# A change to a kernel

A Trainium2 kernel in raw Bass. Each change is traced through the code before it is run; then its result is given, and at the end why.

## The inputs

From the reference program:

~~~python
kernel_name = 'mk_vit_tower_d1_tok_img768_r4_48a25b'
~~~

The reference program's inputs, by name, type and shape:

~~~text
x: float32 [64, 3, 96, 96]
L0_tok_conv_w: float32 [192, 3, 16, 16]
L0_tok_conv_b: float32 [192]
L0_tok_pos_table: float32 [1024, 192]
L0_attn_Wq: float32 [192, 192]
L0_attn_Wk: float32 [192, 192]
L0_attn_bk: float32 [192]
L0_attn_Wv: float32 [192, 192]
L0_attn_bv: float32 [192]
L0_attn_gq: float32 [192]
L0_attn_gk: float32 [192]
L0_attn_Wo: float32 [192, 192]
L0_attn_bo: float32 [192]
L0_ffn_Ws: float32 [192, 9]
L0_ffn_bs: float32 [9]
L0_ffn_W1: float32 [9, 192, 768]
L0_ffn_b1: float32 [9, 768]
L0_ffn_W2: float32 [9, 768, 192]
L0_ffn_b2: float32 [9, 192]
~~~

## The kernel

This version passes the check below. Parts that the changes do not touch are left out, as marked.

~~~python
from contextlib import ExitStack
import concourse.bass as bass
from concourse import mybir
F32 = mybir.dt.float32
I32 = mybir.dt.int32
ALU = mybir.AluOpType
ACT = mybir.ActivationFunctionType
AX = mybir.AxisListType
P = 128
IMAGES, CHANNELS, SIDE = 64, 3, 96
PATCH = 16
GRID = SIDE // PATCH
SEQ = GRID * GRID
TOKENS = IMAGES * SEQ
TILES = TOKENS // P
D = 192
DB = D - P
PIXELS = CHANNELS * PATCH * PATCH
KC = PIXELS // P
HEADS, HD = 12, 16
HEADS_A = P // HD
TRIPLE = 3
# ... lines 23 to 29 stand in the diff
WCOLS = DFF + FH
EXPERTS = 9
EPS = 1e-5
HALF = P // 2
HALVES = (TOKENS + (EXPERTS - 1) * (HALF - 1)) // HALF
GROUPS = (HALVES + 1) // 2
SPLIT = (EXPERTS - 1) // 2
WHOLE = GROUPS - SPLIT
ROW = D + 2
ROW_PARTS = ((0, 2), (2, 8), (8, TILES))
BASES_FIRST = 12
FOUR = 4
FOURS = IMAGES // FOUR
FT = FOUR * SEQ
KEYS = SEQ // 2
KW = TRIPLE * KEYS
MB = 2 * FOUR
NP = 2 * MB
NS = NP * SEQ
NK = 2 * FOUR * P
XT_AT, PROJECT_AT, QKT_AT = 1, 2, 3
SPREAD_AT, SCORE_AT, WEIGH_AT = 5, 6, 7
WO_AT, XN2_AT, ROUTE_AT = 8, 9, 10
UP_AT, DOWN_AT = 17, 18
# ... lines 54 to 60 stand in the diff
ZERO_AT = 9
RING = 4
ROWS_RING = 8
TE = TILES * EXPERTS
POS_TABLE_SIDE = 32
CONSTS = {}
_at = 0
for _name, _n in (("ident", P), ("before", P), ("ones", P), ("first", EXPERTS), ("thresholds", TILES),
                  ("groups", GROUPS), ("keep", TE), ("heads_a", HEADS_A), ("heads_b", HEADS - HEADS_A),
                  ("parity", 2)):
    CONSTS[_name] = (_at, _at + _n)
    _at += _n
NCONST = _at
def at_step(s, first, count):
    return s - first if 0 <= s - first < count else None
def done_by(s, first, count):
    return max(0, min(s - first + 1, count))
# ... lines 78 to 81 left out
def placed(table, s, place):
    found = [t for t, at in table.items() if at == (s, place)]
    return found[0] if found else None
def placed_before(table, s, place=0):
    return len([t for t, at in table.items() if at < (s, place)])
TURNED = {}
for _s in range(STEPS):
    for _kind, _t in (("x", at_step(_s, XT_AT, TILES)), ("qk", at_step(_s, QKT_AT, TILES)),
                      ("y", placed(XN2_PLACE, _s, 0)), ("y", placed(XN2_PLACE, _s, 1))):
        if _t is not None:
            TURNED[_kind, _t] = len(TURNED) + 1
def vit_kernel(nc, patches, conv_w, conv_b, pos, w_qkv, w_o, gq, gk, w_router, w1, w1_rest, w2, b2, consts, ids, out):
# ... lines 94 to 96 left out
    with ExitStack() as ctx:
        def sb(name, cols, dt=F32):
            return ctx.enter_context(nc.sbuf_tensor(name, [P, cols], dt))
        def sem(name):
            return ctx.enter_context(nc.semaphore(name))
        def psum(name, banks=1):
            return ctx.enter_context(nc.psum_tensor(name, [P, banks * 512], F32))
        conv_bank, turn_bank, qk_bank, vo_bank = (psum(n) for n in ("conv_bank", "turn_bank", "qk_bank", "vo_bank"))
        score_banks = psum("score_banks", 2)
        up_banks = psum("up_banks", 2)
        def half(banks, g):
            return banks[:, g * 512:(g + 1) * 512]
        W1 = sb("W1", WCOLS)
        B1T = sb("B1T", EXPERTS * FC)
        B1R = [sb(f"B1R{i}", FC) for i in range(RING)]
        B1 = sb("B1", P)
        W2 = sb("W2", EXPERTS * FC * D)
        B2 = sb("B2", EXPERTS * D)
        H = sb("H", TILES * D)
# ... lines 116 to 122 stand in the diff
        KEEP1 = sb("KEEP1", TILES)
        SHARE = sb("SHARE", TILES)
        SLOT = sb("SLOT", TILES, I32)
        IDS = sb("IDS", TILES, I32)
        SLOT_ROWS = sb("SLOT_ROWS", 2 * GROUPS)
        GROUP_EXPERT = sb("GROUP_EXPERT", WHOLE + 2 * SPLIT, I32)
        THRESHOLDS = sb("THRESHOLDS", TILES)
        XN2 = sb("XN2", TILES * ROW)
        XN2T = sb("XN2T", TILES * 2 * P)
        HT = [sb(f"HT{i}", DFF) for i in range(2)]
        RT = sb("RT", 7 * TE)
        ZERO = sb("ZERO", ROW)
        def const(name, rows=P):
            a, b = CONSTS[name]
            return CST[0:rows, a:b]
# ... lines 138 to 145 left out
        PT = [cut(KC * P) for _ in range(2)]
        CW = cut(KC * D)
        WQKV = [cut(3 * D) for _ in range(2)]
        XN = [cut(D) for _ in range(2)]
        QKN = [cut(4 * P) for _ in range(2)]
# ... lines 151 to 153 left out
        VS = [cut(FOUR * TRIPLES * DB) for _ in range(2)]
        KR = [cut(NK) for _ in range(2)]
# ... lines 156 to 162 left out
        HTR = HT + [cut(DFF) for _ in range(2)]
        HB = [cut(DFF) for _ in range(2)]
# ... lines 165 to 171 left out
        GAIN = sb("GAIN", 4)
        HM = sb("HM", TRIPLE)
        PM = sb("PM", TRIPLE)
        PM2 = sb("PM2", TRIPLE)
        GM = sb("GM", 2 * TRIPLE)
        STH = sb("STH", 6)
        STH2 = sb("STH2", 6)
        STQK = sb("STQK", 12)
        MVH = [sb(f"MVH{i}", 2) for i in range(2)]
        MVH2 = [sb(f"MVH2{i}", 2) for i in range(2)]
        MVQK = [sb(f"MVQK{i}", 4) for i in range(2)]
# ... lines 183 to 193 left out
        LOG_COL = MB * SEQ
        def xn2_row(t):
            return XN2[:, t * ROW:(t + 1) * ROW]
        def xn2_turned(t):
            return XN2T[:, t * 2 * P:(t + 1) * 2 * P]
        def logits_of(t):
            s = ROUTE_PLACE[t][0]
            return half(score_banks, s % 2 if s >= LATE_AT else 0)[:, LOG_COL:LOG_COL + EXPERTS]
        def common_bank(t):
            return half(score_banks, t % 2) if t + DOWN_AT >= LATE_AT else half(up_banks, 0)
        def qk_of(t):
            return half(up_banks, 1) if t % 2 and t + PROJECT_AT < UP_AT else qk_bank
        def up_weights(n, h):
            return WUP[2 * (n - WHOLE) + h]
        def half_expert(n, h):
            at = WHOLE + 2 * (n - WHOLE) + h
            return GROUP_EXPERT[0:1, at:at + 1]
# ... lines 211 to 217 left out
        mixer_w_in = sem("mixer_w_in")
# ... lines 219 to 234 left out
        taken = sem("taken")
# ... lines 236 to 250 left out
        s_shifted = sem("s_shifted")
# ... lines 252 to 264 left out
        ffn_t_done = sem("ffn_t_done")
        ffn_xt = sem("ffn_xt")
        f1_done = sem("f1_done")
        gelu_done = sem("gelu_done")
        b1_in = sem("b1_in")
        b1_turned = sem("b1_turned")
        b1_ready = sem("b1_ready")
        w1_in = [sem(f"w1_in{i}") for i in range(RING)]
        b1_copied = sem("b1_copied")
        up_w_in = [sem(f"up_w_in{i}") for i in range(SPLIT)]
        down_w_copied = sem("down_w_copied")
        split_up_done = sem("split_up_done")
        split_biased = sem("split_biased")
# ... lines 278 to 283 stand in the diff
        log_exp = sem("log_exp")
        chosen = sem("chosen")
        ranks_done = sem("ranks_done")
        slots_ready = sem("slots_ready")
        groups_ready = sem("groups_ready")
        zeroed = sem("zeroed")
        packed_zeroed = sem("packed_zeroed")
        scattered = sem("scattered")
        xr_in = [sem(f"xr_in{i}") for i in range(ROWS_RING)]
        rows_tagged = sem("rows_tagged")
        slot_rows_in = sem("slot_rows_in")
        y_scaled = sem("y_scaled")
        y_added = [sem(f"y_added{i}") for i in range(RING)]
# ... lines 297 to 302 left out
        def _(sp):
            def load_rows(part):
                t0, t1 = ROW_PARTS[part]
                sp.dma_start(H[:, t0 * D:t1 * D], pos[:, t0 * D:t1 * D]).then_inc(pos_in[part], 16)
# ... lines 307 to 312 left out
            for rows, n in ((slice(0, P), P), (slice(P, D + 1), DB + 1)):
                w = WQKV[rows.start // P][0:n]
                sp.dma_start(w[:, 0:D], w_qkv[rows, 0:D]).then_inc(qkv_w_in, 16)
                sp.dma_start(w[:, D:D + P], w_qkv[rows, D + DB:2 * D]).then_inc(qkv_w_in, 16)
                sp.dma_start(w[:, D + P:2 * D], w_qkv[rows, D:D + DB]).then_inc(qkv_w_in, 16)
                sp.dma_start(w[:, 2 * D:3 * D], w_qkv[rows, 2 * D:3 * D]).then_inc(qkv_w_in, 16)
# ... lines 319 to 325 left out
            def load_v2(q):
# ... lines 327 to 333 left out
                for part in range(2):
                    for copy in range(TRIPLE):
                        row = part * DB + copy * KEYS
                        sp.dma_start(V2[q % 2][row:row + KEYS, :].rearrange("p (n d) -> p n d", n=FOUR),
                                     v_by_image[part * KEYS:(part + 1) * KEYS, q * FOUR:(q + 1) * FOUR, :]).then_inc(v2_in[q % 2], 16)
            def load_up(dst, e, landed):
                sp.dma_start(dst[:, 0:DFF], w1[:, bass.ds(e * DFF, DFF)]).then_inc(landed, 16)
                for g in range(2):
                    sp.dma_start(dst[g * DB:g * DB + DB, DFF:WCOLS],
                                 w1_rest[0:DB, bass.ds(e * DFF + g * FH, FH)]).then_inc(landed, 16)
            def load_down(e, landed):
                cols = slice(e * FC * D, (e + 1) * FC * D)
                sp.dma_start(W2[:, cols], w2[:, cols]).then_inc(landed, 16)
            def load_gains():
                sp.wait_ge(cleared, CLEARED)
                for j, g in enumerate((gq, gk)):
                    for t in range(TRIPLES):
                        b, c = t % 2, t // 2
                        sp.dma_start(GAIN[b * DB:b * DB + TW, 2 * j + c:2 * j + c + 1], g[t * TW:(t + 1) * TW]).then_inc(gains_in, 16)
            def load_mixer():
                for t in range(TRIPLES):
                    b, c = t % 2, t // 2
# ... lines 356 to 362 stand in the diff
            for s in range(STEPS):
                if s == 3:
                    load_rows(2)
                    load_gains()
                if s == 6:
                    load_mixer()
                if 2 <= s < TILES:
                    load_patch(s)
                kv, k2, ke = at_step(s, PROJECT_AT + 2, TILES), at_step(s, SPREAD_AT + 2, FOURS), at_step(s, 9, EXPERTS)
                if kv is not None:
                    store_v(kv)
                if k2 is not None:
                    load_v2(k2)
# ... lines 376 to 378 left out
                elif ke is not None:
# ... lines 380 to 394 left out
            def load_half_up(n, h):
                if n == WHOLE and h == 0:
                    sp.wait_ge(groups_ready, 2)
                    sp.wait_ge(kr_ready, FOURS)
                elif n == WHOLE + 2 and h == 0:
# ... lines 400 to 439 left out
        def _(pe):
            ident = const("ident")
            def conv(t):
# ... lines 443 to 449 left out
                for c in range(KC):
                    last = pe.matmul(conv_bank[:, 0:D], PT[t % 2][:, c * P:c * P + P], CW[:, c * D:c * D + D],
                                     start=c == 0, stop=c == KC - 1)
                last.then_inc(conv_done, 1)
            def transpose_tile(src, dst):
                pe.transpose(dst[:, 0:P], src[:, 0:P], ident)
                return pe.transpose(dst[0:DB, P:2 * P], src[:, P:D], ident)
            def turn_bank_free(kind, t):
                if TURNED[kind, t] > 1:
                    pe.wait_ge(taken, TURNED[kind, t] - 1)
# ... lines 460 to 465 left out
            def transpose_qk(t):
                pe.wait_ge(qk_normed, t + 1)
                turn_bank_free("qk", t)
                for j in range(4):
                    last = pe.transpose(turn_bank[:, j * P:j * P + P], QKN[t % 2][:, j * P:j * P + P], ident)
                last.then_inc(turned, 1)
# ... lines 472 to 475 left out
            def project(t):
                s = t + PROJECT_AT
                pe.wait_ge(taken, TURNED["x", t])
# ... lines 479 to 483 left out
                x, qk = XT[t % 2], qk_of(t)
                pe.matmul(qk[:, 0:2 * D], x[:, 0:P], WQKV[0][:, 0:2 * D], start=True, stop=False)
                pe.matmul(qk[:, 0:2 * D], x[0:DB + 1, P:2 * P], WQKV[1][0:DB + 1, 0:2 * D], start=False, stop=True).then_inc(qk_done, 1)
                if t >= 1:
                    pe.wait_ge(v_copied, t)
                if done_by(s - 1, WEIGH_AT, FOURS):
                    pe.wait_ge(o_copied, done_by(s - 1, WEIGH_AT, FOURS))
                pe.matmul(vo_bank[:, 0:D], x[:, 0:P], WQKV[0][:, 2 * D:3 * D], start=True, stop=False)
                pe.matmul(vo_bank[:, 0:D], x[0:DB + 1, P:2 * P], WQKV[1][0:DB + 1, 2 * D:3 * D], start=False, stop=True).then_inc(v_done, 1)
            def scores(q):
                pe.wait_ge(kr_ready, q + 1)
                if q >= 1:
# ... lines 496 to 501 stand in the diff
                        to = (n * 2 + c) * SEQ
                        m = c * FOUR + n
                        for b in range(2):
                            rows = slice(b * DB, b * DB + TW)
                            image = c * TOKENS + q * FT + n * SEQ
                            for part in range(2):
                                at = m * P + part * DB
                                last = pe.matmul(half(score_banks, b)[part * DB:part * DB + keys, to:to + SEQ],
                                                 KR[q % 2][rows, at:at + keys], QK[rows, image:image + SEQ], start=True, stop=True)
                last.then_inc(scores_done, 1)
            def weigh_v(q):
                s = q + WEIGH_AT
                pe.wait_ge(vs_ready, q + 1)
                pe.wait_ge(v_copied, done_by(s, PROJECT_AT, TILES))
                if q >= 1:
                    pe.wait_ge(o_copied, q)
                width = DB if q == 0 else TW
                for c in range(2):
                    for n in range(FOUR):
                        for b in range(2):
                            at = (n * TRIPLES + 2 * c + b) * DB
                            m = b * MB + n * 2 + c
                            col = O_COL + c * FT + n * SEQ
                            last = pe.matmul(vo_bank[b * DB:b * DB + width, col:col + SEQ], VS[q % 2][:, at:at + width],
                                             PR[q % 2][:, m * SEQ:(m + 1) * SEQ], start=True, stop=True)
                last.then_inc(pv_done, 1)
            def project_o(t):
                pe.wait_ge(o_copied, fours_for(t))
                if t == 0:
                    pe.wait_ge(mixer_w_in, 16 * 9)
                pe.wait_ge(h_added, done_by(WO_PLACE[t][0], 0, TILES))
                if t >= 1:
                    pe.wait_ge(h2_added, t)
                a, b = (QK[:, c * TOKENS + t * P:c * TOKENS + (t + 1) * P] for c in range(2))
                pe.matmul(conv_bank[:, 0:D], a[0:OROWS], WO[0:OROWS, 0:D], start=True, stop=False)
                pe.matmul(conv_bank[:, 0:D], b[0:OROWS + 1], WO[0:OROWS + 1, D:2 * D], start=False, stop=True).then_inc(w_done, 1)
            def route(t):
                s = ROUTE_PLACE[t][0]
                pe.wait_ge(taken, TURNED["y", t])
                if t >= 1:
                    pe.wait_ge(log_copied, t)
                if done_by(s - 1, SCORE_AT, FOURS):
                    pe.wait_ge(s_shifted, done_by(s - 1, SCORE_AT, FOURS))
                if s >= LATE_AT:
                    pe.wait_ge(y_used, s - DOWN_AT - 1)
# ... lines 547 to 553 stand in the diff
                    if guard is not None and at == 0:
                        pe.wait_ge(gelu_done, 2 * guard + 1 + g)
                    pe.matmul(half(banks, g)[:, at:at + P], w[:, c * P:c * P + P], x[:, 0:P],
                              start=at == 0, stop=False, skip_group_check=True)
            def up_rest(x, w, banks):
                for c in range(FC // 2):
                    at = c * P
                    for g in range(2):
                        rows = slice(g * DB, g * DB + DB)
                        last = pe.matmul(half(banks, g)[:, at:at + P], w[rows, DFF + at:DFF + at + P], x[rows, P:2 * P],
                                         start=False, stop=True, skip_group_check=True)
                        if c == FC // 2 - 1:
                            last.then_inc(f1_done, 1)
            def down(n, h, expert, to):
                for c in range(FC):
                    if c % (FC // 2) == 0:
                        pe.wait_ge(gelu_done, 2 * n + 1 + c // (FC // 2))
                    last = pe.matmul(to[:, 0:D], h[:, c * P:c * P + P], W2[:, bass.ds((expert * FC + c) * D, D)],
                                     start=c == 0, stop=c == FC - 1)
                last.then_inc(y_done, 1)
            def common_up(t):
# ... lines 575 to 578 left out
                elif t + DOWN_AT <= LATE_AT:
                    pe.wait_ge(y_used, t)
                pe.wait_ge(taken, TURNED["y", t])
                up_wide(t, xn2_turned(t), W1, up_banks, t - 1 if t >= 1 else None)
                up_rest(xn2_turned(t), W1, up_banks)
            def common_down(t):
                if t + DOWN_AT >= LATE_AT:
                    pe.wait_ge(s_shifted, FOURS)
                    pe.wait_ge(log_copied, placed_before(ROUTE_PLACE, t + DOWN_AT, 2))
# ... lines 588 to 597 left out
            def group_banks(n):
                return score_banks if n % 2 else up_banks
            def transpose_group(n):
# ... lines 601 to 603 left out
                elif n == 1:
                    pe.wait_ge(groups_ready, 1)
                transpose_tile(XF[n % ROWS_RING], vo_bank if n % 2 else turn_bank).then_inc(ffn_t_done, 1)
            def mixer(s, place):
                kr, kw, ky = (placed(table, s, place) for table in (ROUTE_PLACE, WO_PLACE, XN2_PLACE))
                if kr is not None:
                    route(kr)
                if kw is not None:
                    project_o(kw)
                if ky is not None:
                    transpose_xn2(ky)
            for s in range(LATE_AT):
                kc, kx, kp, kq = (at_step(s, a, TILES) for a in (0, XT_AT, PROJECT_AT, QKT_AT))
                ks, kv = at_step(s, SCORE_AT, FOURS), at_step(s, WEIGH_AT, FOURS)
                kr, kw, ky = (placed(table, s, 0) for table in (ROUTE_PLACE, WO_PLACE, XN2_PLACE))
                ku, kd = at_step(s, UP_AT, TILES), at_step(s, DOWN_AT, TILES)
                if kc is not None:
# ... lines 621 to 627 stand in the diff
                if kp is not None:
                    project(kp)
                if kq is not None:
                    transpose_qk(kq)
                if kw is not None:
                    project_o(kw)
                if s == B1_AT:
                    pe.wait_ge(b1_in, 16)
                    pe.transpose(half(up_banks, 0)[:, 0:EXPERTS * FC], B1[0:EXPERTS * FC, :],
                                 ident[0:EXPERTS * FC, 0:EXPERTS * FC]).then_inc(b1_turned, 1)
                if ku is not None:
                    common_up(ku)
                if ks is not None:
# ... lines 641 to 668 left out
            def split_narrow(n):
# ... lines 670 to 676 left out
                for h in range(2):
                    for c in range(FC // 2):
                        at = c * P
                        for b in range(2):
                            for g in range(2):
                                rows = slice(g * DB, g * DB + DB)
                                pe.matmul(half(banks, g)[b * HALF:(b + 1) * HALF, at + h * HALF:at + (h + 1) * HALF],
                                          up_weights(n, h)[rows, DFF + at + b * HALF:DFF + at + (b + 1) * HALF],
                                          x[rows, P + h * HALF:P + (h + 1) * HALF],
                                          start=h == 0 and c == 0, stop=False, skip_group_check=True)
            def split_wide(n):
                banks, x = group_banks(n), XTF[n % RING]
                for h in range(2):
                    for c in range(FC):
                        g, at = c // (FC // 2), c % (FC // 2) * P
                        for b in range(2):
                            last = pe.matmul(half(banks, g)[b * HALF:(b + 1) * HALF, at + h * HALF:at + (h + 1) * HALF],
                                             up_weights(n, h)[:, c * P + b * HALF:c * P + (b + 1) * HALF], x[:, h * HALF:(h + 1) * HALF],
                                             start=False, stop=True, skip_group_check=True)
                last.then_inc(split_up_done, 1)
# ... lines 697 to 701 left out
            def split_down(n):
# ... lines 703 to 706 left out
                to = qk_bank if n % 2 else conv_bank
                for c in range(FC):
                    for h in range(2):
                        w = WDOWN[n - WHOLE][:, c * D:(c + 1) * D] if h else W2[:, bass.ds((expert * FC + c) * D, D)]
                        last = pe.matmul(to[h * HALF:(h + 1) * HALF, 0:D], HTR[n % RING][:, c * P + h * HALF:c * P + (h + 1) * HALF],
                                         w, start=c == 0, stop=c == FC - 1)
                last.then_inc(y_done, 1)
# ... lines 714 to 736 left out
        def _(act):
            def copy_xt(t):
                act.wait_ge(turned, TURNED["x", t])
                if t >= 2:
                    act.wait_ge(v_done, t - 1)
                act.activation(XT[t % 2][:, 0:P], turn_bank[:, 0:P], ACT.Copy)
                act.activation(XT[t % 2][0:DB, P:2 * P], turn_bank[0:DB, P:2 * P], ACT.Copy).then_inc(taken, 1)
            def copy_twice(dst, src):
                act.activation(dst[:, 0:P], src[:, 0:P], ACT.Copy)
                act.activation(dst[0:DB, P:2 * P], src[0:DB, P:2 * P], ACT.Copy)
                return act.activation(dst[DB:P, P:2 * P], src[0:DB, P:2 * P], ACT.Copy)
            def copy_xn2(t):
                act.wait_ge(turned, TURNED["y", t])
                copy_twice(xn2_turned(t), turn_bank).then_inc(taken, 1)
            def copy_v(t):
# ... lines 752 to 754 left out
                act.activation(VST[t % 2], vo_bank[:, 0:D], ACT.Copy).then_inc(v_copied, 1)
            def copy_qk(t):
                act.wait_ge(turned, TURNED["qk", t])
                qk = QK[:, :].rearrange("p (j n) -> p j n", j=4)
                act.activation(qk[:, :, t * P:(t + 1) * P], turn_bank[:, 0:4 * P].rearrange("p (j n) -> p j n", j=4),
                               ACT.Copy).then_inc(taken, 1)
            def copy_o(q):
                act.wait_ge(pv_done, q + 1)
                o = QK[0:OROWS, 0:2 * TOKENS].rearrange("p (c n) -> p c n", c=2)
                act.activation(o[:, :, q * FT:(q + 1) * FT],
                               vo_bank[0:OROWS, O_COL:O_COL + 2 * FT].rearrange("p (c n) -> p c n", c=2),
                               ACT.Copy).then_inc(o_copied, 1)
            def exp_scores(q):
                act.wait_ge(s_shifted, q + 1)
                act.activation(PR[q % 2][:, 0:NS], PR[q % 2][:, 0:NS], ACT.Exp, scale=HD ** -0.5).then_inc(exp_done, 1)
            def gelu(n, h, b1, banks, guard):
                for g in range(2):
                    act.wait_ge(f1_done, 2 * n + 1 + g)
                    if guard is not None and g == 0:
                        act.wait_ge(y_done, guard + 1)
                    for c in range(FC // 2):
                        to = g * FH + c * P
                        bias = g * (FC // 2) + c
# ... lines 778 to 783 stand in the diff
                ku = at_step(s, UP_AT, TILES)
                ky, ky1 = (placed(XN2_PLACE, s, place) for place in range(2))
                if s == RANKS_AT:
                    act.wait_ge(log_shifted, 1)
# ... lines 788 to 793 stand in the diff
                    copy_v(kp)
                if kq is not None:
                    copy_qk(kq)
                if s == B1_AT:
                    act.wait_ge(b1_turned, 1)
                    act.activation(B1T[:, :], half(up_banks, 0)[:, 0:EXPERTS * FC], ACT.Copy).then_inc(b1_ready, 1)
                if ku is not None:
                    gelu(ku, HT[ku % 2], B1T, up_banks, ku - 2 if ku >= 2 else None)
                if kv is not None:
                    copy_o(kv)
                if s < LATE_AT and ky is not None:
                    copy_xn2(ky)
                if ky1 is not None:
# ... lines 807 to 818 left out
            for pair in two_by_two(0):
                for n in range(pair[0] + 2, min(pair[0] + 4, GROUPS)):
                    copy_group(n)
                for n in pair:
                    if n >= WHOLE:
                        split_gelu(n)
                    else:
                        act.wait_ge(b1_copied, n + 1)
                        gelu(TILES + n, HTR[n % RING], B1R[n % RING], score_banks if n % 2 else up_banks,
                             TILES + n - RING if n >= RING else (TILES - 1 if n < 2 else None))
        @block.vector
        def _(dve):
            def norm(dst, src, mv, rstd):
                return dve.tensor_scalar(dst, src, mv[:, 0:1], rstd, ALU.subtract, ALU.mult)
            for par in range(2):
                dve.memset(XT[par][DB:DB + 1, P:2 * P], 1.0).then_inc(set_up, 1)
                dve.memset(QKN[par][:, 0:P + OROWS], 0.0).then_inc(cleared, 1)
# ... lines 836 to 842 stand in the diff
            def normalise_x(t):
                dve.wait_ge(h_rstd, t + 1)
                if t >= 2:
                    dve.wait_ge(turned, TURNED["x", t - 2])
                    dve.wait_ge(h_plus_xn, t - 1)
                norm(XN[t % 2], H[:, t * D:(t + 1) * D], MVH[t % 2], RSH[t % 2][:, 0:1]).then_inc(xn_ready, 1)
            def normalise_qk(t):
                dve.wait_ge(qk_rstd, t + 1)
                if t >= 2:
                    dve.wait_ge(turned, TURNED["qk", t - 2])
                bank = qk_of(t)
                for j in range(2):
                    padded = QKN[t % 2][:, 2 * j * P:2 * (j + 1) * P].rearrange("p (t w) -> p t w", t=TRIPLES)[:, :, 0:TW]
                    last = norm(padded, bank[:, j * D:j * D + D].rearrange("p (t w) -> p t w", t=TRIPLES),
                                MVQK[t % 2][:, 2 * j:2 * j + 2], RSQK[t % 2][:, j:j + 1])
                last.then_inc(qk_normed, 1)
            def add_conv(t):
# ... lines 860 to 863 left out
                dve.tensor_tensor(h, conv_bank[:, 0:D], h, ALU.add).then_inc(h_added, 1)
# ... lines 865 to 870 left out
            def stats_qk(t):
                dve.wait_ge(qk_done, t + 1)
                bank = qk_of(t)
                for j in range(2):
                    last = dve.bn_stats(STQK[:, 6 * j:6 * j + 6], bank[:, j * D:j * D + D])
                last.then_inc(qk_stats, 1)
                dve.wait_ge(qk_stats, t + 1)
                ride(dve)
                for j in range(2):
                    last = dve.bn_aggr(MVQK[t % 2][:, 2 * j:2 * j + 2], STQK[:, 6 * j:6 * j + 6])
                last.then_inc(qk_aggr, 1)
            def shift_scores(q):
# ... lines 883 to 885 left out
                scored = score_banks[:, :].rearrange("p (b n) -> p b n", b=2)[:, :, 0:NS // 2]
# ... lines 887 to 890 left out
                dve.tensor_tensor(PR[q % 2][:, :].rearrange("p (b m q) -> p b m q", b=2, q=SEQ), scored,
                                  top.unsqueeze(3).to_broadcast([P, 2, MB, SEQ]), ALU.subtract).then_inc(s_shifted, 1)
            def denominators(q):
# ... lines 894 to 903 left out
                dve.tensor_tensor(R2[q % 2][:, :].rearrange("p (m b h) -> p b m h", b=2, h=TRIPLE),
                                  RC[:, :].rearrange("p (b m) -> p b m", b=2).unsqueeze(3).to_broadcast(shape),
                                  PM[:, :].unsqueeze(1).unsqueeze(1).to_broadcast(shape), ALU.mult).then_inc(denom, 1)
            def make_masks():
# ... lines 908 to 910 left out
                dve.tensor_tensor(HM[:, :], heads[:, 0:TRIPLE], heads[:, DB // HD:DB // HD + TRIPLE], ALU.add).then_inc(masks, 1)
                edges = CONSTS["before"][0]
                def before_edges(first):
                    at = edges + first
                    return CST[:, at:at + KW].rearrange("p (h k) -> p h k", k=KEYS)[:, :, 0]
                for to, first in ((PM, 0), (PM2, DB)):
                    dve.tensor_tensor(to[:, :], before_edges(first + KEYS), before_edges(first), ALU.subtract).then_inc(masks, 1)
                dve.tensor_scalar(THRESHOLDS[:, :], const("thresholds"), float(HALF), None, ALU.add).then_inc(masks, 1)
                dve.wait_ge(masks, 4)
                dve.tensor_tensor(PM[:, :], PM[:, :], PM2[:, :], ALU.add).then_inc(masks, 1)
                for c in range(2):
                    last = dve.tensor_scalar(GM[:, c * TRIPLE:(c + 1) * TRIPLE], HM[:, :], GAIN[:, c:c + 1],
                                             GAIN[:, 2 + c:3 + c], ALU.mult, ALU.mult)
                last.then_inc(gains_ready, 1)
            def add_o(t):
                dve.wait_ge(h_plus_xn, t + 1)
                dve.wait_ge(w_done, t + 1)
                h = H[:, t * D:(t + 1) * D]
                dve.tensor_tensor(h, conv_bank[:, 0:D], h, ALU.add).then_inc(h2_added, 1)
                dve.wait_ge(h2_added, t + 1)
                ride(dve)
                dve.bn_stats(STH2[:, :], h).then_inc(h2_stats, 1)
                dve.wait_ge(h2_stats, t + 1)
                ride(dve)
                dve.bn_aggr(MVH2[t % 2][:, :], STH2[:, :]).then_inc(h2_aggr, 1)
# ... lines 936 to 944 stand in the diff
            def add_common(t):
                if t == 0:
                    dve.wait_ge(expert_w_in, 16 * EXPERTS)
                dve.wait_ge(y_done, t + 1)
                bank = common_bank(t)
                dve.tensor_tensor(COMMON[:, :, t * (D // 2):(t + 1) * (D // 2)],
                                  bank[:, 0:D].rearrange("p (g n) -> p g n", g=2),
                                  B2[:, 0:D].rearrange("p (g n) -> p g n", g=2), ALU.add).then_inc(y_used, 1)
            steps = [0]
            def then(ins):
                steps[0] += 1
                ins.then_inc(rt, 1)
                dve.wait_ge(rt, steps[0])
# ... lines 958 to 963 left out
            def over_e(ap):
                return ap.unsqueeze(2).to_broadcast([P, TILES, EXPERTS])
            def over_t(ap):
                return ap.unsqueeze(1).to_broadcast([P, TILES, EXPERTS])
# ... lines 968 to 974 left out
            def choose():
                dve.wait_ge(log_copied, TILES)
                then(dve.reduce_max(top, by_tile(LOG[:, :]), axis=AX.X))
                dve.tensor_tensor(by_tile(shifted), by_tile(LOG[:, :]), over_e(top), ALU.subtract).then_inc(log_shifted, 1)
                then(dve.tensor_tensor(by_tile(scratch), by_tile(LOG[:, :]), over_e(top), ALU.is_equal))
# ... lines 980 to 982 left out
            def shares():
# ... lines 984 to 989 left out
                rows = XN2[:, :].rearrange("p (t w) -> p t w", w=ROW)
                dve.tensor_copy(rows[:, :, D], SHARE[:, :])
                dve.tensor_copy(rows[:, :, D + 1].bitcast(I32), IDS[:, :]).then_inc(rows_tagged, 1)
            def kept():
                then(dve.reciprocal(inverse, prob))
                then(dve.tensor_tensor(inverse, prob, inverse, ALU.mult))
                then(dve.tensor_scalar(keep, prob, -1.0, 1.0, ALU.mult, ALU.add))
                then(dve.tensor_tensor(inverse, inverse, keep, ALU.subtract))
                then(dve.tensor_tensor(inverse, inverse, is0, ALU.mult))
                then(dve.tensor_tensor(KEEP1[:, :], keep, inverse, ALU.add))
            def slots():
                dve.wait_ge(ranks_done, 1)
                then(dve.tensor_copy(by_expert(counts), qk_bank[:, 0:TE].rearrange("p (t e) -> p e t", e=EXPERTS)))
                then(dve.tensor_tensor_scan(running, const("keep"), counts, 0.0, ALU.mult, ALU.add))
# ... lines 1004 to 1007 left out
                then(dve.tensor_tensor(by_expert(scratch), tokens.unsqueeze(2).to_broadcast([P, EXPERTS, TILES]),
                                       THRESHOLDS[:, :].unsqueeze(1).to_broadcast([P, EXPERTS, TILES]), ALU.is_gt))
# ... lines 1010 to 1013 left out
                then(dve.tensor_tensor_scan(ends, const("ones")[:, 0:EXPERTS], whole, 0.0, ALU.mult, ALU.add))
# ... lines 1015 to 1017 left out
                then(dve.tensor_tensor_scan(single_ends, const("ones")[:, 0:EXPERTS], single, 0.0, ALU.mult, ALU.add))
                then(dve.tensor_tensor(beyond, single_ends, single, ALU.subtract))
                then(dve.scalar_tensor_tensor(out=beyond, in0=ends, scalar=2.0, in1=beyond, op0=ALU.mult, op1=ALU.add))
                dve.tensor_scalar(beyond, beyond, -float(HALF), float(HALF * (2 * GROUPS - 1)), ALU.mult, ALU.add)
                then(dve.tensor_tensor(by_tile(rank), conv_bank[:, 0:TE].rearrange("p (t e) -> p t e", e=EXPERTS),
                                       before.rearrange("p (e t) -> p t e", t=TILES), ALU.add))
                then(dve.tensor_tensor(by_tile(left_over), by_tile(rank), over_t(covered), ALU.is_ge))
                dve.tensor_tensor(by_tile(rank), by_tile(rank), over_t(first_row), ALU.add)
                then(dve.tensor_tensor(by_tile(left_over), by_tile(left_over), over_t(beyond), ALU.mult))
                then(dve.tensor_tensor(rank, rank, left_over, ALU.add))
# ... lines 1028 to 1030 left out
                then(dve.tensor_tensor(top, top, pick, ALU.add))
                dve.tensor_copy(SLOT[:, :], top).then_inc(slots_ready, 1)
            def group_experts():
                cmp = GCMP[0:1, :].rearrange("p (g e) -> p g e", e=EXPERTS)
                then(dve.tensor_tensor(cmp, per_e(1)[0:1, :].unsqueeze(1).to_broadcast([1, GROUPS, EXPERTS]),
                                       const("groups", 1).unsqueeze(2).to_broadcast([1, GROUPS, EXPERTS]), ALU.is_le))
# ... lines 1037 to 1039 left out
            def half_experts():
# ... lines 1041 to 1045 left out
                both = SMALL[0:1, 8 * TILES + WHOLE:8 * TILES + GROUPS].unsqueeze(2).to_broadcast([1, SPLIT, 2])
                def by_group(ap):
                    return ap.rearrange("p (n h) -> p n h", h=2)
                then(dve.tensor_scalar(least, single_ends, -1.0, float(2 * SPLIT - 1), ALU.mult, ALU.add))
                then(dve.tensor_tensor(cmp, least.unsqueeze(1).to_broadcast(shape),
                                       const("groups", 1)[:, 0:2 * SPLIT].unsqueeze(2).to_broadcast(shape), ALU.is_ge))
# ... lines 1052 to 1055 left out
                then(dve.tensor_tensor(own, own, apart, ALU.add))
# ... lines 1057 to 1063 left out
            def base(t):
                if t >= 4:
                    dve.wait_ge(out_stored[t % 4], 16 * (t // 4))
                dve.scalar_tensor_tensor(out=BASE[t % 4].rearrange("p (g n) -> p g n", g=2),
                                         in0=COMMON[:, :, t * (D // 2):(t + 1) * (D // 2)], scalar=KEEP1[:, t:t + 1],
                                         in1=H[:, t * D:t * D + D].rearrange("p (g n) -> p g n", g=2),
                                         op0=ALU.mult, op1=ALU.add).then_inc(base_ready, 1)
            def mixer(s, place):
                kr, kw = (placed(table, s, place) for table in (ROUTE_PLACE, WO_PLACE))
                if kr is not None:
                    copy_logits(kr)
                if kr == TILES - 1:
# ... lines 1076 to 1079 left out
            for s in range(LATE_AT):
                kx, kq, kc, kp = (at_step(s, a, TILES) for a in (XT_AT, QKT_AT, 0, PROJECT_AT))
                ks, kv = at_step(s, SCORE_AT, FOURS), at_step(s, WEIGH_AT, FOURS)
                kw, kr = placed(WO_PLACE, s, 0), placed(ROUTE_PLACE, s, 0)
                kd = at_step(s, DOWN_AT, TILES)
                if kx is not None:
                    normalise_x(kx)
                if kq is not None:
                    normalise_qk(kq)
                if kd is not None:
                    add_common(kd)
                if kv is not None:
                    denominators(kv)
                if s == SPREAD_AT - 1:
# ... lines 1094 to 1100 stand in the diff
                if kw is not None:
                    add_o(kw)
                if ks is not None:
                    shift_scores(ks)
                if kw is not None:
                    normalise_x2(kw)
            bases = [0]
            for s in range(LATE_AT, STEPS):
                if s == RANKS_AT:
                    shares()
                    slots()
                mixer(s, 0)
                mixer(s, 1)
# ... lines 1114 to 1130 left out
            def add_b1(n):
                banks = (score_banks if n % 2 else up_banks)[:, :].rearrange("p (g w) -> p g w", g=2)[:, :, 0:FH]
                for h in range(2):
# ... lines 1134 to 1139 left out
                    last = dve.tensor_tensor(HB[n % 2].rearrange("p (g c k) -> p g c k", g=2, k=P)[:, :, :, h * HALF:(h + 1) * HALF],
                                             banks.rearrange("p g (c k) -> p g c k", k=P)[:, :, :, h * HALF:(h + 1) * HALF],
                                             bias.unsqueeze(3).to_broadcast([P, 2, FC // 2, HALF]), ALU.add)
                last.then_inc(split_biased, 1)
            def add_group(n):
# ... lines 1145 to 1153 left out
                for (rows, _), expert in zip(parts, experts):
                    last = dve.tensor_tensor(y[rows], bank[rows, 0:D], B2[rows, bass.ds(expert * D, D)], ALU.add)
                last.then_inc(y_used, 1)
# ... lines 1157 to 1178 left out
        def _(pool):
# ... lines 1180 to 1184 left out
            for kr in KR:
                pool.memset(kr[:, 0:NK].rearrange("p (m w) -> p m w", w=DB)[:, :, KW:DB], 0.0)
            def add_bias(t0, t1):
                h = H[:, t0 * D:t1 * D].rearrange("p (t d) -> p t d", d=D)
                pool.tensor_tensor(h, h, CB[:, :].unsqueeze(1).to_broadcast([P, t1 - t0, D]), ALU.add).then_inc(h_set, 1)
            pool.wait_ge(pos_in[0], 32)
            add_bias(0, 2)
            def inverse_root(var, eps_in, to, counted, eps_done, half_power, done, t):
                pool.wait_ge(counted, t + 1)
                ride(pool)
                pool.tensor_scalar(eps_in, var, EPS, None, ALU.add).then_inc(eps_done, 1)
                pool.wait_ge(eps_done, t + 1)
                pool.tensor_tensor(to, eps_in, half_power, ALU.pow).then_inc(done, 1)
            def add_x(t):
                pool.wait_ge(xn_ready, t + 1)
                h = H[:, t * D:(t + 1) * D]
                pool.tensor_tensor(h, h, XN[t % 2], ALU.add).then_inc(h_plus_xn, 1)
            def spread(q):
                pool.wait_ge(taken, TURNED["qk", tiles_for(q) - 1])
# ... lines 1204 to 1207 left out
                for c in range(2):
                    keys = QK[:, (2 + c) * TOKENS + q * FT:(2 + c) * TOKENS + (q + 1) * FT].rearrange("p (n k) -> p n k", k=KEYS)
                    shape = [P, 2 * FOUR, TRIPLE, KEYS]
                    last = pool.tensor_tensor(KR[q % 2][:, c * NK // 2:(c + 1) * NK // 2].rearrange("p (n w) -> p n w", w=DB)[:, :, 0:KW].rearrange("p n (h k) -> p n h k", k=KEYS),
                                              keys.unsqueeze(2).to_broadcast(shape),
                                              GM[:, c * TRIPLE:(c + 1) * TRIPLE].unsqueeze(1).unsqueeze(3).to_broadcast(shape), ALU.mult)
                last.then_inc(kr_ready, 1)
            def share(q):
                pool.wait_ge(denom, 3 * q + 3)
                pool.wait_ge(v2_in[q % 2], 16 * 2 * TRIPLE * (q // 2 + 1))
                if q == 0:
                    pool.wait_ge(cleared, CLEARED)
                if q >= 2:
                    pool.wait_ge(pv_done, q - 1)
                pool.tensor_tensor(VS[q % 2][:, :].rearrange("p (m w) -> p m w", w=DB)[:, :, 0:TW].rearrange("p m (h d) -> p m h d", d=HD),
                                   V2[q % 2][:, :].rearrange("p (m h d) -> p m h d", h=TRIPLE, d=HD),
                                   R2[q % 2][:, :].rearrange("p (m h) -> p m h", h=TRIPLE).unsqueeze(3).to_broadcast([P, NP, TRIPLE, HD]),
                                   ALU.mult).then_inc(vs_ready, 1)
            for s in range(STEPS):
                kc, kx, kp = (at_step(s, a, TILES) for a in (0, XT_AT, PROJECT_AT))
                kv, kk = at_step(s, WEIGH_AT, FOURS), at_step(s, SPREAD_AT, FOURS)
# ... lines 1229 to 1244 left out
                if t < TILES:
                    for part in (1, 2):
                        if t == ROW_PARTS[part][0]:
                            pool.wait_ge(pos_in[part], 16)
                    add_bias(t, t + 2)
                if s == ZERO_AT:
                    pool.wait_ge(zeroed, 3)
                    pool.dma_start(packed.rearrange("(g p) d -> p g d", p=P),
                                   ZERO[:, :].unsqueeze(1).to_broadcast([P, GROUPS, ROW])).then_inc(packed_zeroed, 16)
# ... lines 1254 to 1263 left out
            for n in range(GROUPS):
                pool.wait_ge(y_scaled, n + 1)
                ride(pool)
                pool.indirect_dma_start(out, bass.IndirectOffsetOnAxis(ap=SLOT_ROWS[:, 2 * n + 1:2 * n + 2].bitcast(I32), axis=0),
                                        YR[n % RING], None, bounds_check=TOKENS - 1, oob_is_err=False,
                                        compute_op=ALU.add).then_inc(y_added[n % RING], 16)
def _consts(np):
# ... lines 1271 to 1274 left out
    put("ident", np.eye(P))
# ... lines 1276 to 1286 left out
def _position_rows(np):
    edges = np.arange(1.0 / POS_TABLE_SIDE, 1.0, 1.0 / POS_TABLE_SIDE, dtype=np.float32)
    at = np.searchsorted(edges, np.arange(0.0, 1.0 - 1e-06, 1.0 / GRID, dtype=np.float32), side="right")
    return (at[:, None] * POS_TABLE_SIDE + at).reshape(-1)
def kernel(**inputs):
# ... lines 1292 to 1294 left out
    g = {k: np.asarray(v) for k, v in inputs.items()}
# ... lines 1296 to 1306 left out
    arrays = {
# ... lines 1308 to 1315 left out
        "w_router": with_row(g["L0_ffn_Ws"], g["L0_ffn_bs"]),
# ... lines 1317 to 1323 left out
    arrays = {f"in_{k}": np.ascontiguousarray(v) for k, v in arrays.items()}
    nc = _bacc.Bacc("TRN2", target_bir_lowering=False, num_devices=1)
    args = [nc.dram_tensor(k, v.shape, mybir.dt.from_np(v.dtype), kind="ExternalInput").ap() for k, v in arrays.items()]
# ... lines 1327 to 1330 left out
~~~

## The check

Each version is built for the chip and then run in the instruction-level simulator with its race detector on. The run must end, and the outputs must be finite and agree with the reference within bounds. A version can fail by a data race, a semaphore race, a deadlock, NaN or inf, wrong values, a read of memory that it has not written, or a refusal by the build. The simulator fills memory that was never written with NaN and refuses most reads of bytes that still belong to an earlier tile.

## Change 1, to the kernel above

~~~diff
--- before.py
+++ after.py
@@ -23,7 +23,7 @@
 TRIPLES = HEADS // TRIPLE
 TW = TRIPLE * HD
 OROWS = P - HD
-CLEARED = 10
+CLEARED = 11
 DFF = 768
 FC = DFF // P
 FH = DFF // 2
@@ -54,7 +54,14 @@
 LATE_AT = 23
 WO_PLACE = {t: (t + WO_AT, 0) for t in range(TILES)} | {16: (23, 1), 17: (24, 0)}
 XN2_PLACE = {t: (t + XN2_AT, 0) for t in range(TILES)} | {16: (24, 1), 17: (25, 0)}
+BATCH = 4
+BATCHES = 3
+BATCHED = BATCH * BATCHES
+QUARTER = P // 4
+BATCH_AT = {k: BATCH * k + BATCH - 1 + ROUTE_AT for k in range(BATCHES)}
 ROUTE_PLACE = {t: (t + ROUTE_AT, 0) for t in range(TILES)} | {15: (24, 1), 16: (25, 0), 17: (25, 1)}
+ROUTE_PLACE |= {12: (23, 0), 13: (23, 1)}
+ROUTE_PLACE |= {t: (BATCH_AT[t // BATCH] + 1, 0) for t in range(BATCHED)}
 RANKS_AT = 26
 STEPS = DOWN_AT + TILES
 B1_AT = 10
@@ -116,7 +123,8 @@
         QK = sb("QK", 4 * TOKENS)
         CST = sb("CST", NCONST)
         WO = sb("WO", 2 * D)
-        WR = sb("WR", 2 * EXPERTS)
+        WR = sb("WR", 2 * QUARTER)
+        LT = sb("LT", P)
         BS = sb("BS", EXPERTS)
         NEGHALF = sb("NEGHALF", 2)
         LOG = sb("LOG", TE)
@@ -278,6 +286,8 @@
         y_done = sem("y_done")
         y_used = sem("y_used")
         router_done = sem("router_done")
+        batch_done = sem("batch_done")
+        batch_copied = sem("batch_copied")
         log_copied = sem("log_copied")
         rt = sem("rt")
         log_shifted = sem("log_shifted")
@@ -356,7 +366,7 @@
                     sp.dma_start(WO[b * DB:b * DB + TW, c * D:(c + 1) * D], w_o[t * TW:(t + 1) * TW]).then_inc(mixer_w_in, 16)
                 sp.dma_start(WO[OROWS:OROWS + 1, D:2 * D], w_o[D:D + 1]).then_inc(mixer_w_in, 16)
                 sp.dma_start(WR[:, 0:EXPERTS], w_router[0:P]).then_inc(mixer_w_in, 16)
-                sp.dma_start(WR[0:DB, EXPERTS:2 * EXPERTS], w_router[P:D]).then_inc(mixer_w_in, 16)
+                sp.dma_start(WR[0:DB, QUARTER:QUARTER + EXPERTS], w_router[P:D]).then_inc(mixer_w_in, 16)
                 sp.dma_start(BS[:], w_router[D:D + 1].to_broadcast([P, EXPERTS])).then_inc(mixer_w_in, 16)
                 sp.dma_start(IDS[:], ids).then_inc(mixer_w_in, 16)
                 sp.dma_start(B1[0:EXPERTS * FC, :], w1_rest[DB:DB + 1, :].rearrange("o (n p) -> (o n) p", p=P)).then_inc(b1_in, 16)
@@ -496,6 +506,8 @@
                     pe.wait_ge(s_shifted, q)
                 if placed_before(ROUTE_PLACE, q + SCORE_AT, 1):
                     pe.wait_ge(log_copied, placed_before(ROUTE_PLACE, q + SCORE_AT, 1))
+                if q + SCORE_AT >= BATCH_AT[0]:
+                    pe.wait_ge(batch_copied, len([k for k, at in BATCH_AT.items() if at <= q + SCORE_AT]))
                 keys = DB if q == 0 else KW
                 for c in range(2):
                     for n in range(FOUR):
@@ -547,7 +559,26 @@
                 x = xn2_turned(t)
                 to = logits_of(t)
                 pe.matmul(to, x[:, 0:P], WR[:, 0:EXPERTS], start=True, stop=False)
-                pe.matmul(to, x[0:DB, P:2 * P], WR[0:DB, EXPERTS:2 * EXPERTS], start=False, stop=True).then_inc(router_done, 1)
+                pe.matmul(to, x[0:DB, P:2 * P], WR[0:DB, QUARTER:QUARTER + EXPERTS], start=False, stop=True).then_inc(router_done, 1)
+            def batch_bank():
+                return half(score_banks, 0)[:, LOG_COL:LOG_COL + P]
+            def route_batch(k):
+                pe.wait_ge(taken, TURNED["y", BATCH * k + BATCH - 1])
+                if done_by(BATCH_AT[k] - 1, SCORE_AT, FOURS):
+                    pe.wait_ge(s_shifted, done_by(BATCH_AT[k] - 1, SCORE_AT, FOURS))
+                if k >= 1:
+                    pe.wait_ge(log_copied, BATCH * k)
+                for part in range(2):
+                    rows = P if part == 0 else DB
+                    for i in range(BATCH):
+                        last = pe.matmul(batch_bank()[i * QUARTER:(i + 1) * QUARTER], WR[0:rows, part * QUARTER:(part + 1) * QUARTER],
+                                         xn2_turned(BATCH * k + i)[0:rows, part * P:(part + 1) * P], start=part == 0, stop=part == 1)
+                last.then_inc(batch_done, 1)
+            def turn_batch(k):
+                pe.wait_ge(batch_copied, k + 1)
+                if done_by(BATCH_AT[k], SCORE_AT, FOURS):
+                    pe.wait_ge(s_shifted, done_by(BATCH_AT[k], SCORE_AT, FOURS))
+                pe.transpose(batch_bank(), LT[:, :], ident).then_inc(router_done, BATCH)
             def up_wide(n, x, w, banks, guard):
                 for c in range(FC):
                     g, at = c // (FC // 2), c % (FC // 2) * P
@@ -621,7 +652,12 @@
                     conv(kc)
                 if kd is not None:
                     common_down(kd)
-                if kr is not None:
+                for k, at in BATCH_AT.items():
+                    if s == at:
+                        route_batch(k)
+                    elif s == at + 1:
+                        turn_batch(k)
+                if kr is not None and kr >= BATCHED:
                     route(kr)
                 if kx is not None:
                     transpose_xn(kx)
@@ -778,6 +814,9 @@
                         last = act.activation(h[:, to:to + P], half(banks, g)[:, c * P:c * P + P], ACT.Gelu,
                                               bias=b1[:, bias:bias + 1])
                     last.then_inc(gelu_done, 1)
+            def copy_batch(k):
+                act.wait_ge(batch_done, k + 1)
+                act.activation(LT[:, :], half(score_banks, 0)[:, LOG_COL:LOG_COL + P], ACT.Copy).then_inc(batch_copied, 1)
             for s in range(STEPS):
                 kx, kp, kq = (at_step(s, a, TILES) for a in (XT_AT, PROJECT_AT, QKT_AT))
                 ks, kv = at_step(s, SCORE_AT, FOURS), at_step(s, WEIGH_AT, FOURS)
@@ -788,6 +827,9 @@
                     act.activation(RT[:, 3 * TE:4 * TE], RT[:, 2 * TE:3 * TE], ACT.Exp).then_inc(log_exp, 1)
                 if s >= LATE_AT and ky is not None:
                     copy_xn2(ky)
+                for k, at in BATCH_AT.items():
+                    if s == at:
+                        copy_batch(k)
                 if kx is not None:
                     copy_xt(kx)
                 if kp is not None:
@@ -836,7 +878,7 @@
                 dve.memset(QKN[par][:, P + OROWS:P + OROWS + 1], 1.0).then_inc(cleared, 1)
                 dve.memset(QKN[par][:, P + OROWS + 1:4 * P], 0.0).then_inc(cleared, 1)
                 dve.memset(VS[par][:, :], 0.0).then_inc(cleared, 1)
-            for t in (GAIN, WO):
+            for t in (GAIN, WO, WR):
                 dve.memset(t[:, :], 0.0).then_inc(cleared, 1)
             dve.wait_ge(cleared, CLEARED)
             dve.wait_ge(h_set, 1)
@@ -936,9 +978,15 @@
             def normalise_x2(t):
                 dve.wait_ge(h2_rstd, t + 1)
                 norm(xn2_row(t)[:, 0:D], H[:, t * D:(t + 1) * D], MVH2[t % 2], RSH2[t % 2][:, 0:1]).then_inc(xn2_ready, 1)
+            def copy_batch_logits(k):
+                if k == 0:
+                    dve.wait_ge(mixer_w_in, 16 * 9)
+                t = BATCH * k
+                dve.wait_ge(router_done, t + BATCH)
+                turned_logits = half(score_banks, 0)[:, LOG_COL:LOG_COL + P].rearrange("p (t e) -> p t e", e=QUARTER)[:, :, 0:EXPERTS]
+                dve.tensor_tensor(LOG[:, t * EXPERTS:(t + BATCH) * EXPERTS].rearrange("p (t e) -> p t e", e=EXPERTS), turned_logits,
+                                  BS[:, :].unsqueeze(1).to_broadcast([P, BATCH, EXPERTS]), ALU.add).then_inc(log_copied, BATCH)
             def copy_logits(t):
-                if t == 0:
-                    dve.wait_ge(mixer_w_in, 16 * 9)
                 dve.wait_ge(router_done, t + 1)
                 dve.tensor_tensor(LOG[:, t * EXPERTS:(t + 1) * EXPERTS], logits_of(t), BS[:, :],
                                   ALU.add).then_inc(log_copied, 1)
@@ -1094,7 +1142,10 @@
                     make_masks()
                 if kc is not None:
                     add_conv(kc)
-                if kr is not None:
+                for k, at in BATCH_AT.items():
+                    if s == at + 1:
+                        copy_batch_logits(k)
+                if kr is not None and kr >= BATCHED:
                     copy_logits(kr)
                 if kp is not None:
                     stats_qk(kp)
~~~

### Trace

1. The diff, hunk by hunk.
 - `CLEARED` goes from 10 to 11.
 - New constants: `BATCH_AT` = {0:13, 1:17, 2:21}. `ROUTE_PLACE` becomes tiles 0-3 (14,0), 4-7 (18,0), 8-11 (22,0), 12 (23,0), 13 (23,1), 14 (24,0); 15 to 17 are unchanged.
 - SBUF: `WR` is widened to 64 columns, and `LT` is a new [128,128].
 - New semaphores `batch_done` and `batch_copied`.
 - The second `WR` DMA lands at column 32.
 - PE `scores` gains a wait on `batch_copied`.
 - PE gains `route_batch` and `turn_batch`, in score bank 0, columns 288 to 415.
 - The PE step loop calls them and skips `route` below tile 12.
 - ACT gains `copy_batch` into `LT`.
 - DVE gains a memset of `WR`, and `copy_batch_logits` with its place in the loop; the `mixer_w_in` wait moves there.

2. The clearing count. Each `par` gives three `QKN` memsets and one `VS` memset, so two trips give 8. `for t in (GAIN, WO, WR)` gives 3, a total of 11. Could the memset of `WR` land after its DMA? `load_gains` at s=3 has `sp.wait_ge(cleared, CLEARED)`, and `load_mixer` follows on the same queue at s=6, so the wait precedes issue of the `WR` loads. Columns 9..31 and 41..63 therefore hold zeros, not NaN.

3. Who completes `WR` before PE reads it? `project_o(0)` at s=8 waits `mixer_w_in` for 16*9, and `route_batch(0)` comes at s=13 on PE. The number of mixer DMAs is unchanged. `BS` is read by DVE first in `copy_batch_logits(0)`, which carries the same wait.

4. Shapes of `route_batch`. The stationary operand is [128,32], then [64,32]; the moving operand is [128,128], then [64,128]; the output is partitions 32i to 32i+31, 128 columns. Columns 288+128=416 fit the 512 of one bank. The Trainium skill (TensorE) allows a column tile starting at 0, 32, 64 or 96, so start 96 with 32 rows is legal.

5. Does a `start` of one tile clear another's partial sum? Four groups are open at once in bank 0: part 0 for i=0..3, then part 1. The skill's PSUM page says that `first_mm` clears bits over the bank times the quadrants written. Each group owns exactly one quadrant, so part 1 adds to its own part 0. All 128 partitions are written before ACT reads them.

6. First trip, s=13. `route_batch(0)` waits `taken` for `TURNED["y",3]`; XN2 place of tile 3 is s=12, and PE meets it already issued. It waits `s_shifted` ≥ done_by(12,6,16)=7, so DVE has finished reading scores 0..6 from bank 0. ACT's `copy_batch(0)` waits `batch_done` 1. PE's `scores(7)` waits `batch_copied` ≥ 1, so no PE write meets ACT's read. DVE reads the bank again only after `scores(7)`, hence after ACT. No bank conflict here.

7. s=14. `turn_batch(0)` waits `batch_copied` 1 and `s_shifted` ≥ done_by(13)=8, so DVE has left bank 0. The transpose raises `router_done` to 4. DVE waits 4, reads the bank, and raises `log_copied` to 4. `scores(8)` waits `log_copied` ≥ placed_before((14,1))=4. The write after the read is ordered.

8. Middle trip, s=17 and 18. `route_batch(1)` waits `s_shifted` 11 and `log_copied` 4. Is `LT` overwritten under the transpose? `copy_batch(1)` needs `batch_done` 2; `route_batch(1)` runs after `log_copied` 4, which needed the first transpose complete. Ordered. `router_done` reaches 8 and `log_copied` 8.

9. Last trip, s=21 and 22. `scores(15)` waits `batch_copied` 3; `turn_batch(2)` waits `s_shifted` 16. `log_copied` reaches 12.

10. Layout. `LT` holds row 32i+e, column token; turned, column 32i+e of a token's row. `rearrange("p (t e) -> p t e", e=QUARTER)[:, :, 0:EXPERTS]` takes the nine logits of each of four tiles, matching `LOG` columns t*9 to (t+4)*9. One input is PSUM and the other SBUF, so the DVE operand rule holds.

11. A cycle? At s=13 ACT blocks first on `batch_done`, while PE issues `route_batch` before `transpose_xn`, `project` and the others that need ACT. Its waits look to step 12 of ACT and DVE. At s=21 the preceding `common_down(3)` needs `gelu(3)`, done by ACT at s=20. At s=14 DVE's copy waits on a transpose that needs only `s_shifted` of s=13. No loop closes.

12. Tiles 12 and 13, now at s=23 in bank 1. `route(12)` waits `log_copied` 12, `s_shifted` 16 and `y_used` 4. `route(13)` waits `log_copied` 13, and DVE's `mixer(23,0)` copies tile 12 before its `mixer(23,1)`. `common_down(5)` uses bank 1 and waits placed_before((23,2))=14, past both. The existing (24,1) and (25,1) routes already pair place 1 with that count, so the issue position of the down step admits it; the late PE loop itself is left out. `route(14)` uses bank 0 after `log_copied` 14. `route(16)` in bank 1 at s=25 waits `y_used` 6, which covers `add_common(5)`.

13. Counts. `log_copied` ends at 3*4+6=18=`TILES`, which `choose` waits for. `router_done` reaches 13 with `route(12)`, and `copy_logits(12)` waits 13. Each of these two semaphores has one incrementing engine. `placed(...)` at 14, 18 and 22 returns 0, 4 and 8, all below `BATCHED`, so nothing is routed twice.

14. An increment of 4 from a compute instruction: the Trainium skill's overview states an increment of 1 for compute semaphores. No printed line shows a refusal of 4, and the waits are met only at whole batches. This stays a residual risk of a build refusal. SBUF growth is 512+184 bytes per partition; the total cannot be formed from what is printed.

15. Weighing. No wrong value, unordered access or cycle follows from the steps. The riskiest new access is the batch region sharing bank 0 with the scores; it is closed by `pe.wait_ge(batch_copied, ...)` in `scores` and the `s_shifted` wait in `turn_batch`. The forecast is a pass, with the increment of 4 as the main doubt.

Verdict before the run: it passes the check (chance of passing: 82 in 100).

### Result

The version passed the check. It also gave the right result on a Trainium2 chip.

## Why change 1 passed

A near version deadlocked:

~~~text
DeadlockException: Deadlock detected!
simulate(): machine quiescent with 9 timeline(s) still parked — deadlock:
  Core 0: PE waits for DVE, DVE waits for PE.
  Core 0: PE is stuck at I-2579 (EventSemaphore, just before kernel.py:560): log_copied (Sem181) is 12 and must be >= 13. DVE I-6579 (TensorTensor, kernel.py:990) would add 1, but DVE is stuck at it; 4 more instructions would add to it.
  Core 0: DVE is stuck at I-6579 (TensorTensor, kernel.py:990): router_done (Sem178) is 12 and must be >= 14. PE I-2581 (Matmult, kernel.py:561) would add 1, but comes 2 instructions after I-2579, where PE is stuck; 4 more instructions would add to it.
[cut]
~~~

From that version to this one:

~~~diff
--- before.py
+++ after.py
@@ -61,4 +61,5 @@
 BATCH_AT = {k: BATCH * k + BATCH - 1 + ROUTE_AT for k in range(BATCHES)}
 ROUTE_PLACE = {t: (t + ROUTE_AT, 0) for t in range(TILES)} | {15: (24, 1), 16: (25, 0), 17: (25, 1)}
+ROUTE_PLACE |= {12: (23, 0), 13: (23, 1)}
 ROUTE_PLACE |= {t: (BATCH_AT[t // BATCH] + 1, 0) for t in range(BATCHED)}
 RANKS_AT = 26
~~~

The change passes because every tile from 12 up is still routed exactly once. The fragile place is `placed`, which returns `found[0]`, one tile per slot. `ROUTE_PLACE |= {t: (BATCH_AT[t // BATCH] + 1, 0) for t in range(BATCHED)}` moves tiles 8 to 11 to (22, 0), which is also 12 + `ROUTE_AT`, tile 12's old slot.

Without the differing line, tile 8 is found at step 22, and `if kr is not None and kr >= BATCHED` drops it. Tile 12 is never routed on PE or copied on DVE. Tile 13, at (23, 0), is the next one. PE waits `log_copied` ≥ 13 while it is 12; DVE waits `router_done` ≥ 14 while it is 12. Those are the message's numbers. Its five adders, one named and four more, fit tiles 13 to 17.

`ROUTE_PLACE |= {12: (23, 0), 13: (23, 1)}` gives tile 12 and tile 13 free slots. Of `log_copied`, tile 12 then needs 12, which the batches have given, and it brings `router_done` to 13; tile 13 brings it to 14. `common_down(5)` reads the same table and waits for 14 copies. The deciding rule comes from the code, and the message confirms it.

The trace in hindsight. The forecast was right. Step 12 decided it, with the lookup in step 13: tiles 12 and 13 run at step 23 and the counts reach 13 and then 14. Neither step names the shared slot (22, 0) as the risk.

Step 11 is false in "a transpose that needs only `s_shifted` of s=13": `turn_batch(0)` also waits `batch_copied` ≥ 1, as step 7 had said.

Step 12 rested on the left-out late PE loop. The result settles step 14's doubt: the increments of 4 on `router_done` and `log_copied` built, passed and gave the right result on the chip, although the Trainium skill's overview states 1 for compute semaphores.

To carry over. When a change moves entries of a schedule table whose lookup returns one entry per slot, check that no moved entry shares a slot with one still to be looked up, and that the counted waits still meet every entry.
